# A change to a kernel

A Trainium2 kernel in raw Bass. Each change is traced through the code before it is run; then its result is given, and at the end why.

## The inputs

From the reference program:

~~~python
kernel_name = 'mk_dlrm_tower_d1_rec_r8_e531a7'
~~~

The reference program's inputs, by name, type and shape:

~~~text
dense_ctx: float32 [512, 16]
ids: int32 [512, 39]
tbl_0: float32 [1250, 16]
tbl_1: float32 [12500, 16]
tbl_2: float32 [1250, 16]
tbl_3: float32 [1000, 16]
tbl_4: float32 [125000, 16]
tbl_5: float32 [1000, 16]
tbl_6: float32 [12500, 16]
tbl_7: float32 [12500, 16]
tbl_8: float32 [1000, 16]
tbl_9: float32 [1250, 16]
tbl_10: float32 [12500, 16]
tbl_11: float32 [1250, 16]
tbl_12: float32 [1000, 16]
tbl_13: float32 [1250, 16]
tbl_14: float32 [1000, 16]
tbl_15: float32 [1000, 16]
tbl_16: float32 [12500, 16]
tbl_17: float32 [1250, 16]
tbl_18: float32 [12500, 16]
tbl_19: float32 [1250, 16]
tbl_20: float32 [125000, 16]
tbl_21: float32 [1000, 16]
tbl_22: float32 [1000, 16]
tbl_23: float32 [12500, 16]
tbl_24: float32 [1000, 16]
tbl_25: float32 [1250, 16]
tbl_26: float32 [1250, 16]
tbl_27: float32 [1250, 16]
tbl_28: float32 [12500, 16]
tbl_29: float32 [12500, 16]
tbl_30: float32 [12500, 16]
tbl_31: float32 [125000, 16]
tbl_32: float32 [12500, 16]
tbl_33: float32 [12500, 16]
tbl_34: float32 [12500, 16]
tbl_35: float32 [125000, 16]
tbl_36: float32 [1000, 16]
tbl_37: float32 [125000, 16]
tbl_38: float32 [12500, 16]
W_top1: float32 [400, 512]
b_top1: float32 [512]
W_top2: float32 [512, 256]
b_top2: float32 [256]
W_top3: float32 [256, 1]
L0_rec_f0: float32 [1521, 128]
L0_rec_f1: float32 [4992, 128]
L0_rec_f2: float32 [4992, 128]
~~~

## The kernel

This version passes the check below. Parts that the changes do not touch are left out, as marked.

~~~python
from contextlib import ExitStack
import numpy as np
import concourse.bass as bass
from concourse import mybir
F32 = mybir.dt.float32
F32R = mybir.dt.float32r
I32 = mybir.dt.int32
ALU = mybir.AluOpType
ACT = mybir.ActivationFunctionType
AX_X = mybir.AxisListType.X
B = 512
F = 39
D = 16
M = 128
P = 128
FEATURES = 3 * M + 16
H1, H2 = 512, 256
COLS = 512
BLK = 8
GROUPS = B // P
TPG = 4
TILES = GROUPS * TPG
NBLK = COLS // P
LO = 64
KX = LO + F
FS = F + 1
SMALL = 14
ROWS = 125
CHUNKS = 10
FG = 10
ROT = 4
SPLIT = 4
C0 = 7
# ... lines 34 to 36 left out
NSEL = FG + 1 + C0
SEL_COLS = NSEL * P + FS
SEL_FROM = FG * P
REPS = 1 + C0
Z_RING = 4
FPB = 4
BANKS = 10
SLOTS = NBLK * BANKS
# ... lines 45 to 49 left out
B_STEP = 4
PROD_LAG = 1
HIGH_LAG = 2
LOW_LAG = 3
CONTRACT_LAG = 7
X1_AT = 35
S_LAG = 16
# ... lines 57 to 69 stand in the diff
    return n % BANKS in BY_ACT
def act_banks(n):
    return n // BANKS * len(BY_ACT) + sum(1 for j in BY_ACT if j <= n % BANKS)
def dve_terms(n):
    per_block = sum(len(fields_of(j)) for j in range(BANKS) if j not in BY_ACT)
# ... lines 75 to 80 stand in the diff
def small_fields(tables):
    return sorted(range(len(tables)), key=lambda f: tables[f].shape[0])[:SMALL]
def gathers_at(t, s):
    if t < 2:
        at = t * SLOTS + s
        lo, hi = (FIRST_GATHERS + (F - FIRST_GATHERS) * x // (2 * SLOTS - 4) for x in (at, at + 1))
        return 1, range(min(lo, F), min(hi, F))
    g = 2 + (t - 2) // TPG
    at = (t - 2) % TPG * SLOTS + s
    lo, hi = (F * x // (TPG * SLOTS - 4) for x in (at, at + 1))
    return g, range(min(lo, F), min(hi, F)) if g < GROUPS else range(0)
def cross_network(nc, ids, ids_small, row_numbers, small_tables, tables, w0a, w0b, w1, w1_w, w2, wt1, bt1, wt2, bt2, wt3, dense_t, selectors, identity, mask8, out):
    with ExitStack() as ctx:
        def sb(name, shape, dt=F32):
            return ctx.enter_context(nc.sbuf_tensor(name, shape, dt))
        def ps(name, shape):
            return ctx.enter_context(nc.psum_tensor(name, shape, F32))
        def sem(name):
            return ctx.enter_context(nc.semaphore(name))
        w1_hi = sb("w1_hi", [P, F, M], F32R)
        w1_lo = sb("w1_lo", [P, F, M], F32R)
        w0_hi = sb("w0_hi", [P, C0, M], F32R)
        w0_lo = sb("w0_lo", [P, C0, M], F32R)
        w2_sb = sb("w2_sb", [P, F, M])
        wt1_sb = sb("wt1_sb", [P, 4, H1])
        wt2_sb = sb("wt2_sb", [P, H1 // P, H2])
        wt3_sb = sb("wt3_sb", [P, H2 // P])
        bt1_sb = sb("bt1_sb", [P, H1 // P])
        bt2_sb = sb("bt2_sb", [P, H2 // P])
        sel = sb("sel", [P, SEL_COLS - SEL_FROM], F32R)
        ident = sb("ident", [P, P])
# ... lines 112 to 117 stand in the diff
        x0_three = sb("x0_three", [P, COLS])
        x0_rows = sb("x0_rows", [P, 2, TPG * NBLK, FS])
# ... lines 120 to 127 stand in the diff
        sum2 = sb("sum2", [P, 2 * M])
        x2_sb = sb("x2_sb", [P, 2, M])
        diag = sb("diag", [P, NBLK, BLK, FS])
        s_sb = sb("s_sb", [P, FS, P])
        r1_sb = sb("r1_sb", [P, 2, P])
        r2_sb = sb("r2_sb", [P, P])
        r3_sb = sb("r3_sb", [P, P])
        dense_sb = sb("dense_sb", [16, B])
        h1_sb = sb("h1_sb", [P, H1 // P, P])
        h2_sb = sb("h2_sb", [P, H2 // P, P])
        y_sb = sb("y_sb", [1, B])
        w1_raw = s_sb[:, 0:F, :]
# ... lines 140 to 161 stand in the diff
        weights_in = sem("weights_in")
        w1_in = sem("w1_in")
        top_in = sem("top_in")
        w2_in = sem("w2_in")
# ... lines 166 to 171 stand in the diff
        small_hi = sem("small_hi")
        small_lo = sem("small_lo")
        w0_sum = sem("w0_sum")
        sel_in = sem("sel_in")
        w0_hi_in = sem("w0_hi_in")
        w0_lo_in = sem("w0_lo_in")
        w1_hi_in = sem("w1_hi_in")
        w1_lo_in = sem("w1_lo_in")
        gathered = [sem(f"gathered_{i}") for i in range(GROUPS)]
        prep_t = sem("prep_t")
        cols_hi = sem("cols_hi")
        cols_lo = sem("cols_lo")
        rows_t = sem("rows_t")
        rows_in = sem("rows_in")
        rep_ready = sem("rep_ready")
        three_in = sem("three_in")
# ... lines 188 to 193 stand in the diff
        r1_in = sem("r1_in")
        y_ready = sem("y_ready")
        terms_in = sem("terms_in")
        y_act = sem("y_act")
        four_in = sem("four_in")
        two_in = sem("two_in")
        x2_in = sem("x2_in")
# ... lines 201 to 208 left out
        h2_in = sem("h2_in")
        o_ready = sem("o_ready")
        o_in = sem("o_in")
        y_out = sem("y_out")
        small = small_fields(tables)
        others = [f for f in range(F) if f not in small]
        block = ctx.enter_context(nc.Block())
# ... lines 216 to 222 stand in the diff
            sp.dma_start(sel_raw, selectors[:, SEL_FROM:SEL_COLS]).then_inc(weights_in, 16)
            sp.dma_start(w0a_raw, w0a).then_inc(weights_in, 16)
            sp.dma_start(w0b_raw, w0b).then_inc(weights_in, 16)
            sp.dma_start(ident[:, :], identity[:, 0:P]).then_inc(weights_in, 16)
            sp.dma_start(mask_sb[:, :], mask8).then_inc(weights_in, 16)
            for a in range(4):
                for j in range(4):
# ... lines 230 to 236 stand in the diff
            sp.dma_start(wt3_sb[:, :], wt3).then_inc(top_in, 16)
# ... lines 238 to 246 stand in the diff
        @block.gpsimd
        def _(pool):
            def gather(g, f):
                pool.indirect_dma_start(
                    out=emb[:, g % 2, f, :], out_offset=None, in_=tables[f][:, :],
                    in_offset=bass.IndirectOffsetOnAxis(ap=ids_sb[:, g, f:f + 1], axis=0),
                ).then_inc(gathered[g], 16)
            def low_part(u, c):
                n = C0 * u + c
                pool.wait_ge(z_hi_in, n + 1)
                if n >= Z_RING:
                    pool.wait_ge(z_done, n - Z_RING + 1)
                pool.tensor_tensor(z_lo[:, n % Z_RING, :], z[:, n % Z_RING, :], z_hi[:, n % Z_RING, :].bitcast(F32),
                                   ALU.subtract).then_inc(z_lo_in, 1)
            def fold_scaled(k):
                pool.wait_ge(y_act, act_banks(BANKS * k + BANKS - 1))
                pool.tensor_tensor(sum4[:, :], scaled[:, k % 2, 0, :], scaled[:, k % 2, 1, :],
                                   ALU.add).then_inc(four_in, 1)
                pool.wait_ge(four_in, k + 1)
                pool.tensor_tensor(sum2[:, :], sum4[:, 0:2 * M], sum4[:, 2 * M:4 * M], ALU.add).then_inc(two_in, 1)
            def finish_x2(k):
# ... lines 268 to 270 left out
                                   ALU.add).then_inc(two_in, 1)
                if k >= 2:
                    pool.wait_ge(s_ready, k - 1)
                pool.wait_ge(two_in, 2 * k + 2)
                pool.tensor_tensor(x2_sb[:, k % 2, :], sum2[:, 0:M], sum2[:, M:2 * M], ALU.add).then_inc(x2_in, 1)
            pool.wait_ge(ids_in, 16)
            for f in others:
# ... lines 278 to 287 stand in the diff
                    if j == BY_ACT[-1] + 1:
                        fold_scaled(k)
                    if j == 0 and k > 0:
                        finish_x2(k - 1)
                    c = s - LOW_LAG - B_AT
                    if t + 1 < TILES and c >= 0 and c % B_STEP == 0 and c // B_STEP < C0:
                        low_part(t + 1, c // B_STEP)
# ... lines 295 to 323 stand in the diff
                    act.wait_ge(prod, C0 * u)
                copy(x0_three[:, :], rep[:, :]).then_inc(three_in, 1)
            def high_part(u, c):
                n = C0 * u + c
                act.wait_ge(prod, n + 1)
                if n >= Z_RING:
                    act.wait_ge(z_done, n - Z_RING + 1)
                copy(z_hi[:, n % Z_RING, :], z[:, n % Z_RING, :]).then_inc(z_hi_in, 1)
            def x1_high(u):
                act.wait_ge(z_done, C0 * u + C0)
                if u >= 2:
                    act.wait_ge(y_ready, SLOTS * (u - 1))
                copy(x1_hi[:, u % 2, :], acc0[:, :]).then_inc(x1_hi_in, 1)
            def scale_bank(n):
# ... lines 338 to 342 left out
                for i, f in enumerate(fields_of(j)):
                    done = act.activation(scaled[:, k % 2, BY_ACT.index(j), i * M:(i + 1) * M],
                                          y2[n % RING][:, i * M:(i + 1) * M], ACT.Copy,
                                          scale=x0_rows[:, t // TPG % 2, k % (TPG * NBLK), f:f + 1])
                done.then_inc(y_act, 1)
            def s_out(k):
                act.wait_ge(s_ready, k + 1)
                at = BLK * (k % (TPG * NBLK))
                if at == 0 and k > 0:
                    act.wait_ge(r3_ready, k // (TPG * NBLK))
                copy(s_sb[:, :, at:at + BLK],
                     side[:, 0:BLK * FS].rearrange("p (b f) -> p f b", f=FS)).then_inc(s_in, 1)
            def r2_out(g):
                act.wait_ge(s_in, (g + 1) * TPG * NBLK)
                if g > 0:
                    act.wait_ge(h1_ready, g)
                copy(r2_sb[:, :], s_sb[:, F, :])
            def r3_out(g):
                act.wait_ge(r3_ready, g + 1)
                copy(r3_sb[:, :], side[:, 0:P]).then_inc(r3_in, 1)
            def h1_out(g):
                act.wait_ge(h1_ready, g + 1)
                for c in range(H1 // P):
                    done = act.activation(h1_sb[:, c, :], side[:, c * P:(c + 1) * P], ACT.Relu, bias=bt1_sb[:, c:c + 1])
                done.then_inc(h1_in, 1)
            def h2_out(g):
                act.wait_ge(h2_ready, g + 1)
                for c in range(H2 // P):
                    done = act.activation(h2_sb[:, c, :], side[:, c * P:(c + 1) * P], ACT.Relu, bias=bt2_sb[:, c:c + 1])
                done.then_inc(h2_in, 1)
            def y_out_of(g):
# ... lines 374 to 380 stand in the diff
            copy(sel[:, :], sel_raw).then_inc(sel_in, 1)
# ... lines 382 to 399 stand in the diff
                    n = t * SLOTS + s
                    if by_act(n):
                        scale_bank(n)
                    if t + 1 < TILES:
                        if s == A_AT + 1:
                            three(t + 1)
                        c = s - HIGH_LAG - B_AT
                        if c >= 0 and c % B_STEP == 0 and c // B_STEP < C0:
                            high_part(t + 1, c // B_STEP)
                        if s == X1_AT:
                            x1_high(t + 1)
                    k = s_block_at(t, s - 1)
                    if k is not None:
# ... lines 413 to 418 stand in the diff
                        if s - 1 in R_AT:
                            rows(g + 1, R_AT.index(s - 1))
                    if q == 0 and t > 0:
                        if s == L3_AT + L3_SLOTS:
                            r3_out(g - 1)
                        if s == H1_AT + 4:
                            h1_out(g - 1)
# ... lines 426 to 429 left out
            for k in range(LAST_BLOCKS, BLOCKS):
                s_out(k)
            r2_out(GROUPS - 1)
            r3_out(GROUPS - 1)
            h1_out(GROUPS - 1)
            h2_out(GROUPS - 1)
# ... lines 436 to 455 stand in the diff
                if u >= 2:
                    dve.wait_ge(y_ready, SLOTS * (u - 1))
                dve.tensor_tensor(x1_lo[:, u % 2, :], acc0[:, :], x1_hi[:, u % 2, :].bitcast(F32),
                                  ALU.subtract).then_inc(x1_lo_in, 1)
            def sum_x1(u):
                if u >= 2 * TPG and u % TPG == 0:
                    dve.wait_ge(h1_ready, u // TPG - 1)
                at = 2 * NBLK * TPG * (u % TPG)
                dve.tensor_reduce(r1_sb[:, u // TPG % 2, at:at + NBLK * BLK].rearrange("p (k b) -> p k b", b=BLK),
                                  acc0[:, :].rearrange("p (k d b) -> p k b d", d=D, b=BLK),
                                  AX_X, ALU.add).then_inc(r1_in, 1)
            def add_bank(n):
# ... lines 468 to 474 left out
                for i, f in enumerate(fields_of(j)):
                    x0_f = x0_rows[:, t // TPG % 2, k % (TPG * NBLK), f:f + 1]
                    part = acc[:, k % 2, (in_block + i) % 2, :]
                    term = y2[n % RING][:, i * M:(i + 1) * M]
                    if in_block + i < 2:
                        dve.tensor_scalar(part, term, x0_f, None, ALU.mult).then_inc(terms_in, 1)
                    else:
# ... lines 482 to 488 stand in the diff
                row = NBLK * (t % TPG) + at
                dve.tensor_tensor(diag[:, at:at + n, :, :],
                                  x0_rows[:, t // TPG % 2, row:row + n, None, :].to_broadcast([P, n, BLK, FS]),
                                  mask_sb[:, None, :, None].to_broadcast([P, n, BLK, FS]),
# ... lines 493 to 532 stand in the diff
                g, q = t // TPG, t % TPG
                for s in range(SLOTS):
                    n = t * SLOTS + s
                    if not by_act(n):
                        add_bank(n)
                    if t + 1 < TILES:
                        c = s - PROD_LAG - B_AT
                        if c >= 0 and c % B_STEP == 0 and c // B_STEP < C0:
                            product(t + 1, c // B_STEP)
                        if s == X1_AT + 1:
                            x1_low(t + 1)
                        if s == X1_AT + 2:
                            sum_x1(t + 1)
                    if s in DIAG_AT:
                        spread_rows(t, DIAG_AT.index(s))
                    if q == 2 and g + 1 < GROUPS and s - 2 in T_AT:
# ... lines 549 to 563 stand in the diff
                which = (SEL_A if c < 0 else SEL_B + c) - FG
                at = u % TPG * COLS
                pe.matmul(rep_bank(u, c)[:, :], sel[0:KX, which * P:(which + 1) * P],
                          x0_cols[:, u // TPG % 2, at:at + COLS], start=True, stop=True).then_inc(rep_ready, 1)
            def contract(u, c):
                n = C0 * u + c
                s = n % Z_RING
                if c == 0 and u > 0:
                    pe.wait_ge(r1_in, u)
# ... lines 573 to 579 stand in the diff
                t = k // NBLK
                if n >= RING and by_act(n - RING):
                    pe.wait_ge(y_act, act_banks(n - RING))
                elif n >= RING:
                    pe.wait_ge(terms_in, dve_terms(n - RING))
                if n % SLOTS == 0:
# ... lines 586 to 588 left out
                cols = slice(k % NBLK * P, k % NBLK * P + P)
                dst = y2[n % RING][:, 0:len(f) * M]
                hi = w1_hi[:, f[0]:f[-1] + 1, :].rearrange("p f m -> p (f m)")
                lo = w1_lo[:, f[0]:f[-1] + 1, :].rearrange("p f m -> p (f m)")
                pe.matmul(dst, x1_hi[:, t % 2, cols], hi, start=True, stop=False)
                pe.matmul(dst, x1_hi[:, t % 2, cols], lo, start=False, stop=False)
                pe.matmul(dst, x1_lo[:, t % 2, cols], hi, start=False, stop=True).then_inc(y_ready, 1)
            def s_block(k):
                pe.wait_ge(x2_in, k + 1)
                pe.wait_ge(diag_in, k // 2 + 1)
                pe.matmul(side[:, 0:BLK * FS], x2_sb[:, k % 2, :],
                          diag[:, k % NBLK, :, :].rearrange("p b f -> p (b f)"),
                          start=True, stop=True).then_inc(s_ready, 1)
            def layer3(g, fields):
                if fields[0] == 0:
                    pe.wait_ge(s_in, (g + 1) * TPG * NBLK)
                    pe.wait_ge(w2_in, 16)
                    if g > 0:
                        pe.wait_ge(r3_in, g)
                for f in fields:
                    mm = pe.matmul(side[:, 0:P], w2_sb[:, f, :], s_sb[:, f, :], start=f == 0, stop=f == F - 1)
                if fields[-1] == F - 1:
                    mm.then_inc(r3_ready, 1)
            def top1(g, c):
                if c == 0:
                    pe.wait_ge(r3_in, g + 1)
                    pe.wait_ge(r1_in, TPG * (g + 1))
                    pe.wait_ge(top_in, 112)
                cut = slice(c * P, (c + 1) * P)
                for i, x in enumerate((r1_sb[:, g % 2, :], r2_sb[:, :], r3_sb[:, :])):
                    pe.matmul(side[:, cut], wt1_sb[:, i, cut], x, start=i == 0, stop=False)
                mm = pe.matmul(side[:, cut], wt1_sb[0:16, 3, cut], dense_sb[:, g * P:(g + 1) * P], start=False, stop=True)
                if c == H1 // P - 1:
                    mm.then_inc(h1_ready, 1)
            def top2(g, c):
                if c == 0:
                    pe.wait_ge(h1_in, g + 1)
                cut = slice(c * P, (c + 1) * P)
                for i in range(H1 // P):
                    mm = pe.matmul(side[:, cut], wt2_sb[:, i, cut], h1_sb[:, i, :], start=i == 0, stop=i == 3)
                if c == H2 // P - 1:
                    mm.then_inc(h2_ready, 1)
            def top3(g):
                pe.wait_ge(h2_in, g + 1)
                for i in range(H2 // P):
                    mm = pe.matmul(side[0:1, 0:P], wt3_sb[:, i:i + 1], h2_sb[:, i, :], start=i == 0, stop=i == 1)
# ... lines 635 to 677 stand in the diff
                    layer2(t * SLOTS + s)
                    if t + 1 < TILES:
# ... lines 680 to 687 stand in the diff
                            c = c // B_STEP
                            if c == 0:
                                pe.wait_ge(three_in, t + 2)
                            else:
                                pe.wait_ge(prod, C0 * (t + 1) + c)
                            replicate(t + 1, c)
                        c = s - CONTRACT_LAG - B_AT
                        if c >= 0 and c % B_STEP == 0 and c // B_STEP < C0:
                            contract(t + 1, c // B_STEP)
                    k = s_block_at(t, s)
                    if k is not None:
                        if q == 0 and s == S_LAG and t > 0:
                            pe.wait_ge(r3_in, g)
                        elif q == 0 and s == S_LAG + BANKS and t > 0:
                            pe.wait_ge(h2_in, g)
# ... lines 703 to 718 stand in the diff
                            if i == 0:
                                pe.wait_ge(gathered[g + 1], 16 * F)
                                pe.wait_ge(s_in, NBLK * t)
# ... lines 722 to 738 stand in the diff
                            layer3(g - 1, range(F * at // L3_SLOTS, F * (at + 1) // L3_SLOTS))
                        if 0 <= s - H1_AT < 4:
                            if s == H1_AT:
                                pe.wait_ge(s_in, NBLK * t + 1)
                            top1(g - 1, s - H1_AT)
                        if 0 <= s - H2_AT < 2:
# ... lines 745 to 758 left out
def selector_matrices():
    s = np.zeros((F + 1, SEL_COLS), np.float32)
# ... lines 761 to 767 left out
    for c in range(C0):
# ... lines 769 to 772 left out
    for f in range(FS):
        s[f, NSEL * P + f] = 1.0
    full = np.zeros((P, SEL_COLS), np.float32)
    full[0:F + 1] = s
    full[LO:LO + F] = s[0:F]
    return full
def kernel(**inputs):
    import concourse.bacc as bacc
    from concourse.bass_utils import run_bass_kernel_spmd
    f0 = np.asarray(inputs["L0_rec_f0"]).reshape(F, F, M)
    f1 = np.asarray(inputs["L0_rec_f1"]).reshape(F, M, M)
    f2 = np.asarray(inputs["L0_rec_f2"]).reshape(F, M, M)
    w0a = np.zeros((P, C0, M), np.float32)
    w0b = np.zeros((P, C0, M), np.float32)
    for c in range(C0):
# ... lines 788 to 794 left out
    w1 = np.zeros((P, FG * SPLIT, M), np.float32)
    w1_w = np.zeros((P, FG, M), np.float32)
    for g in range(FG):
        for j in range(4):
            if 4 * g + j < F:
                for r in range(ROT):
                    at = 32 * ((j + r) % 4)
                    dst = w1[:, SPLIT * g + r] if r < SPLIT else w1_w[:, g]
                    dst[32 * j:32 * j + 32] = f1[4 * g + j, at:at + 32]
    position = np.arange(P)
    tables = [np.asarray(inputs[f"tbl_{f}"]) for f in range(F)]
    small = small_fields(tables)
    small_tables = np.zeros((ROWS, SMALL, CHUNKS, D), np.float32)
    for i, f in enumerate(small):
        small_tables[:, i, 0:tables[f].shape[0] // ROWS] = tables[f].reshape(-1, ROWS, D).transpose(1, 0, 2)
    ids_small = np.ascontiguousarray(np.asarray(inputs["ids"]).T[small, 0:P])
    row_numbers = (np.arange(CHUNKS)[None, :] * ROWS + np.arange(ROWS)[:, None]).astype(np.float32)
    mask8 = (position[:, None] % BLK == np.arange(BLK)[None, :]).astype(np.float32)
    arrays = {
        "ids": np.asarray(inputs["ids"]),
        "ids_small": ids_small, "row_numbers": row_numbers, "small_tables": small_tables,
        **{f"tbl_{f}": np.asarray(inputs[f"tbl_{f}"]) for f in range(F)},
        "w0a": w0a, "w0b": w0b, "w1": w1, "w1_w": w1_w,
        "w2": np.ascontiguousarray(f2.transpose(1, 0, 2)),
# ... lines 819 to 832 left out
    cross_network(nc, ap["ids"], ap["ids_small"], ap["row_numbers"], ap["small_tables"], [ap[f"tbl_{f}"] for f in range(F)], ap["w0a"], ap["w0b"], ap["w1"], ap["w1_w"], ap["w2"],
# ... lines 834 to 837 left out
~~~

## The check

Each version is built for the chip and then run in the instruction-level simulator with its race detector on. The run must end, and the outputs must be finite and agree with the reference within bounds. A version can fail by a data race, a semaphore race, a deadlock, NaN or inf, wrong values, a read of memory that it has not written, or a refusal by the build. The simulator fills memory that was never written with NaN and refuses most reads of bytes that still belong to an earlier tile.

## Change 1, to the kernel above

~~~diff
--- before.py
+++ after.py
@@ -57,13 +57,20 @@
 LAST_BLOCKS = (TILES * SLOTS - 2 - S_LAG) // BANKS + 1
 T_AT = (8, 11, 18, 21)
 R_AT = (28, 31)
+FIRST_R_AT = (2, 6)
 DIAG_AT = (2, 12)
 L3_AT = 7
 L3_SLOTS = 9
 H1_AT = 18
 H2_AT = 23
 Y_AT = 29
-FIRST_GATHERS = 13
+FIRST_GATHERS = 9
+EARLY_GATHERS = 5
+CHOSEN = 4
+FOUND = 4
+PARTS_AT = F * M - SMALL * CHUNKS * 2 * D
+W1_CUTS = (0, 8, 14, 20, 26, F)
+W1_FROM = 10
 def fields_of(j):
     return range(FPB * j, min(FPB * j + FPB, F))
 def by_act(n):
@@ -75,6 +82,15 @@
     return n // BANKS * per_block + sum(len(fields_of(j)) for j in range(n % BANKS + 1) if j not in BY_ACT)
 def b_slot(c):
     return B_AT + B_STEP * c
+def prepared(g):
+    return 1 + 4 * (g + 1)
+def rows_made(g):
+    return 1 + 2 * (g + 1)
+FIRST_ROWS = ((0, 4), (4, 12), (12, 16))
+def low_by_dve(n):
+    return 0 < n < C0 and n % 2 == 1
+def lows(n, dve):
+    return sum(1 for m in range(n + 1) if low_by_dve(m) == dve)
 def s_block_at(t, s):
     k = t * SLOTS + s - S_LAG
     return k // BANKS if k >= 0 and k % BANKS == 0 else None
@@ -112,6 +128,7 @@
         mask_sb = sb("mask_sb", [P, BLK])
         numbers = sb("numbers", [P, CHUNKS])
         tick = sb("tick", [1, 1])
+        ones = sb("ones", [1, P], F32R)
         ids_sb = sb("ids_sb", [P, GROUPS, F], I32)
         emb = sb("emb", [P, 2, F, D])
         x0_cols = sb("x0_cols", [KX, 2, TPG * COLS], F32R)
@@ -120,8 +137,8 @@
         z = sb("z", [P, Z_RING, COLS])
         z_parts = sb("z_parts", [P, 2, Z_RING, COLS], F32R)
         z_hi, z_lo = z_parts[:, 0], z_parts[:, 1]
-        x1_hi = sb("x1_hi", [P, 2, COLS], F32R)
-        x1_lo = sb("x1_lo", [P, 2, COLS], F32R)
+        x1_parts = sb("x1_parts", [P, 2, 2, COLS], F32R)
+        x1_hi, x1_lo = x1_parts[:, 0], x1_parts[:, 1]
         acc = sb("acc", [P, 2, 2, M])
         scaled = sb("scaled", [P, 2, len(BY_ACT), FPB * M])
         sum4 = sb("sum4", [P, FPB * M])
@@ -140,22 +157,23 @@
         z_flat = z[:, :, :].rearrange("p a n -> p (a n)")
         w0a_raw = z_flat[:, 0:C0 * M].rearrange("p (c m) -> p c m", c=C0)
         w0b_raw = z_flat[:, C0 * M:2 * C0 * M].rearrange("p (c m) -> p c m", c=C0)
-        w0_raw = diag[:, :, :, :].rearrange("p a b f -> p (a b f)")[:, 0:C0 * M].rearrange("p (c m) -> p c m", c=C0)
-        sel_raw = scaled[:, :, :, :].rearrange("p a b n -> p (a b n)")[:, 0:SEL_COLS - SEL_FROM]
+        w0_raw = x0_rows[:, :, :, :].rearrange("p a b f -> p (a b f)")[:, 0:C0 * M].rearrange("p (c m) -> p c m", c=C0)
+        sel_raw = diag[:, :, :, :].rearrange("p a b f -> p (a b f)")[:, 0:SEL_COLS - SEL_FROM]
+        ids_row = scaled[:, :, :, :].rearrange("p a b n -> p (a b n)")[0:1, 0:SMALL * P].bitcast(I32)
+        ids_real_row = x0_cols[0:1, 0, 0:SMALL * P]
         w2_flat = w2_sb[:, :, :].rearrange("p f m -> p (f m)")
-        small_ids = w2_flat[:, 0:SMALL * P].rearrange("p (s b) -> p s b", b=P)
-        small_rows = w2_flat[:, SMALL * P:SMALL * P + SMALL * CHUNKS * D].rearrange(
-            "p (s c d) -> p s c d", c=CHUNKS, d=D)
-        ids_spread = wt1_sb[:, :, :].rearrange("p a b -> p (a b)")[:, 0:SMALL * P].bitcast(I32).rearrange(
-            "p (s b) -> p s b", b=P)
-        small_parts = w1_lo[:, :, :].rearrange("p f m -> p (f m)")[:, 0:SMALL * CHUNKS * 2 * D].rearrange(
+        small_rows = w2_flat[:, 0:SMALL * CHUNKS * D].rearrange("p (s c d) -> p s c d", c=CHUNKS, d=D)
+        small_parts = w1_lo[:, :, :].rearrange("p f m -> p (f m)")[:, PARTS_AT:].rearrange(
             "p (s c d) -> p s c d", c=CHUNKS, d=2 * D)
-        chosen = z_parts[:, :, :, :].rearrange("p a b n -> p (a b n)")[:, 0:3 * CHUNKS * P].rearrange(
-            "p (a c b) -> p a c b", c=CHUNKS, b=P)
+        z_chosen = z_parts[:, :, :, :].rearrange("p a b n -> p (a b n)")
+        x1_chosen = x1_parts[:, :, :, :].rearrange("p a b n -> p (a b n)")
+        chosen = [ap[:, at:at + CHUNKS * P].rearrange("p (c b) -> p c b", b=P)
+                  for ap, at in ((z_chosen, 0), (z_chosen, CHUNKS * P), (z_chosen, 2 * CHUNKS * P), (x1_chosen, 0))]
         y2 = [ps(f"y2_{i}", [P, COLS]) for i in range(RING)]
         rep = ps("rep", [P, COLS])
         acc0 = ps("acc0", [P, COLS])
         side = ps("side", [P, COLS])
+        ids_banks = [rep, acc0, side, y2[4]]
         ids_in = sem("ids_in")
         small_in = sem("small_in")
         tables_in = sem("tables_in")
@@ -166,6 +184,8 @@
         blank = sem("blank")
         nearly = sem("nearly")
         ids_real = sem("ids_real")
+        ones_in = sem("ones_in")
+        ids_spread = sem("ids_spread")
         is_row = sem("is_row")
         looked_up = sem("looked_up")
         small_done = sem("small_done")
@@ -188,6 +208,7 @@
         prod = sem("prod")
         z_hi_in = sem("z_hi_in")
         z_lo_in = sem("z_lo_in")
+        z_lo_dve = sem("z_lo_dve")
         z_done = sem("z_done")
         x1_hi_in = sem("x1_hi_in")
         x1_lo_in = sem("x1_lo_in")
@@ -216,7 +237,7 @@
         @block.sync
         def _(sp):
             sp.dma_start(ids_sb[:, :, :], ids.rearrange("(g p) f -> p g f", p=P)).then_inc(ids_in, 16)
-            sp.dma_start(ids_spread, ids_small.partition_broadcast(P)).then_inc(small_in, 16)
+            sp.dma_start(ids_row, ids_small.rearrange("s b -> (s b)")[None, :]).then_inc(small_in, 16)
             sp.dma_start(numbers[0:ROWS, :], row_numbers).then_inc(small_in, 16)
             for rows in (slice(0, 112), slice(112, ROWS)):
                 sp.dma_start(small_rows[rows], small_tables[rows]).then_inc(tables_in, 16)
@@ -230,7 +251,8 @@
                     r, n = (a - j) % 4, (F - j + 3) // 4
                     sp.dma_start(w1_raw[32 * a:32 * a + 32, j:F:4, :],
                                  w1[32 * j:32 * j + 32, r:SPLIT * (n - 1) + r + 1:SPLIT, :]).then_inc(w1_in, 16)
-            sp.wait_ge(ids_real, 1)
+            sp.wait_ge(looked_up, SMALL)
+            sp.dma_start(w2_sb[:, :, :], w2).then_inc(w2_in, 16)
             sp.dma_start(wt1_sb[:, 0:3, :], wt1[0:3 * P, :].rearrange("(c p) n -> p c n", p=P)).then_inc(top_in, 16)
             sp.dma_start(wt1_sb[0:16, 3, :], wt1[3 * P:FEATURES, :]).then_inc(top_in, 16)
             sp.dma_start(wt2_sb[:, :, :], wt2.rearrange("(c p) n -> p c n", p=P)).then_inc(top_in, 16)
@@ -238,9 +260,6 @@
             sp.dma_start(bt1_sb[:, :], bt1).then_inc(top_in, 16)
             sp.dma_start(bt2_sb[:, :], bt2).then_inc(top_in, 16)
             sp.dma_start(dense_sb[:, :], dense_t).then_inc(top_in, 16)
-            sp.wait_ge(is_row, SMALL)
-            sp.wait_ge(small_lo, 1)
-            sp.dma_start(w2_sb[:, :, :], w2).then_inc(w2_in, 16)
             sp.wait_ge(o_in, GROUPS)
             sp.dma_start(out.rearrange("b o -> o b"), y_sb[:, :]).then_inc(y_out, 16)
             sp.wait_ge(y_out, 16)
@@ -278,10 +297,13 @@
                 if f == others[-5]:
                     pool.memset(tick[:, :], 0.0).then_inc(nearly, 1)
                 gather(0, f)
-            for f in range(FIRST_GATHERS):
+            for f in range(EARLY_GATHERS):
                 gather(1, f)
             for c in range(C0):
-                low_part(0, c)
+                if not low_by_dve(c):
+                    low_part(0, c)
+            for f in range(EARLY_GATHERS, FIRST_GATHERS):
+                gather(1, f)
             for t in range(TILES):
                 for s in range(SLOTS):
                     k, j = NBLK * t + s // BANKS, s % BANKS
@@ -295,29 +317,40 @@
                     g, fields = gathers_at(t, s)
                     for f in fields:
                         if g >= 2 and f == 0:
-                            pool.wait_ge(prep_t, 4 * (g - 1))
+                            pool.wait_ge(prep_t, prepared(g - 2))
                         gather(g, f)
             finish_x2(BLOCKS - 1)
         def block_view(ap):
             return ap.rearrange("p (k d b) -> p d k b", d=D, b=BLK)
-        def prep_bank(g, dq):
-            return y2[dq] if g == 0 else side
-        def rows_bank(g, i):
-            return (acc0, y2[4])[i] if g == 0 else side
+        def rest_bank(dq):
+            return (side, y2[4])[dq % 2]
         def rep_bank(u, c):
             return y2[c % 4] if u == 0 and c >= 0 else rep
         @block.scalar
         def _(act):
             def copy(dst, src):
                 return act.activation(dst, src, ACT.Copy)
+            def first_columns_hi():
+                act.wait_ge(prep_t, 1)
+                copy(block_view(x0_cols[0:F, 0, 0:COLS]),
+                     side[0:F, :].rearrange("p (d k b) -> p d k b", d=D, b=BLK)).then_inc(cols_hi, 1)
+            def rest_columns_hi(dq):
+                act.wait_ge(prep_t, dq + 2)
+                copy(block_view(x0_cols[0:F, 0, COLS:])[:, 4 * dq:4 * dq + 4],
+                     rest_bank(dq)[0:F, 0:4 * 96].rearrange("p (d k b) -> p d k b", d=4, b=BLK)).then_inc(cols_hi, 1)
             def columns_hi(g, dq):
-                act.wait_ge(prep_t, g * 4 + dq + 1)
+                act.wait_ge(prep_t, prepared(g - 1) + dq + 1)
                 copy(block_view(x0_cols[0:F, g % 2, :])[:, 4 * dq:4 * dq + 4],
-                     prep_bank(g, dq)[0:F, :].rearrange("p (d k b) -> p d k b", d=4, b=BLK)).then_inc(cols_hi, 1)
+                     side[0:F, :].rearrange("p (d k b) -> p d k b", d=4, b=BLK)).then_inc(cols_hi, 1)
+            def first_rows(i):
+                act.wait_ge(rows_t, i + 1)
+                a, b = FIRST_ROWS[i]
+                copy(x0_rows[:, 0, a:b, :],
+                     (y2[4] if i == 0 else side)[:, 0:(b - a) * FS].rearrange("p (k f) -> p k f", f=FS)).then_inc(rows_in, 1)
             def rows(g, i):
-                act.wait_ge(rows_t, g * 2 + i + 1)
+                act.wait_ge(rows_t, rows_made(g - 1) + i + 1)
                 copy(x0_rows[:, g % 2, 8 * i:8 * i + 8, :],
-                     rows_bank(g, i)[:, 0:8 * FS].rearrange("p (k f) -> p k f", f=FS)).then_inc(rows_in, 1)
+                     side[:, 0:8 * FS].rearrange("p (k f) -> p k f", f=FS)).then_inc(rows_in, 1)
             def three(u):
                 act.wait_ge(rep_ready, REPS * u + 1)
                 if u > 0:
@@ -374,7 +407,7 @@
                 act.wait_ge(o_ready, g + 1)
                 copy(y_sb[:, g * P:(g + 1) * P], side[0:1, 0:P]).then_inc(o_in, 1)
             act.wait_ge(small_in, 32)
-            copy(small_ids, ids_spread).then_inc(ids_real, 1)
+            copy(ids_real_row, ids_row).then_inc(ids_real, 1)
             act.wait_ge(tables_in, 32)
             copy(small_parts[0:ROWS, :, :, 0:D], small_rows[0:ROWS]).then_inc(small_hi, 1)
             act.wait_ge(weights_in, 80)
@@ -382,18 +415,18 @@
             act.wait_ge(w0_sum, 1)
             copy(w0_hi[:, :, :], w0_raw).then_inc(w0_hi_in, 1)
             act.wait_ge(w1_in, 256)
-            copy(w1_hi[:, :, :], w1_raw).then_inc(w1_hi_in, 1)
+            for a, b in zip(W1_CUTS, W1_CUTS[1:]):
+                cut = slice(a, b)
+                copy(w1_hi[:, cut, :], w1_raw[:, cut, :]).then_inc(w1_hi_in, 1)
             act.wait_ge(blank, 1)
-            for dq in range(4):
-                columns_hi(0, dq)
+            first_columns_hi()
             three(0)
-            for i in range(2):
-                rows(0, i)
+            first_rows(0)
             for c in range(C0):
                 high_part(0, c)
-            act.wait_ge(w0_lo_in, 1)
+                if c >= 3:
+                    rest_columns_hi(c - 3)
             x1_high(0)
-            act.wait_ge(w1_lo_in, 1)
             for t in range(TILES):
                 g, q = t // TPG, t % TPG
                 for s in range(SLOTS):
@@ -413,6 +446,8 @@
                         s_out(k)
                         if k % (TPG * NBLK) == TPG * NBLK - 1:
                             r2_out(k // (TPG * NBLK))
+                    if t == 0 and s - 1 in FIRST_R_AT:
+                        first_rows(1 + FIRST_R_AT.index(s - 1))
                     if q == 2 and g + 1 < GROUPS:
                         if s - 1 in T_AT:
                             columns_hi(g + 1, T_AT.index(s - 1))
@@ -436,20 +471,38 @@
             y_out_of(GROUPS - 1)
         @block.vector
         def _(dve):
+            def first_columns_lo():
+                dve.wait_ge(cols_hi, 1)
+                dve.tensor_tensor(block_view(x0_cols[LO:LO + F, 0, 0:COLS]),
+                                  side[0:F, :].rearrange("p (d k b) -> p d k b", d=D, b=BLK),
+                                  block_view(x0_cols[0:F, 0, 0:COLS].bitcast(F32)), ALU.subtract).then_inc(cols_lo, 1)
+            def rest_columns_lo(dq):
+                dve.wait_ge(cols_hi, dq + 2)
+                d = slice(4 * dq, 4 * dq + 4)
+                dve.tensor_tensor(block_view(x0_cols[LO:LO + F, 0, COLS:])[:, d],
+                                  rest_bank(dq)[0:F, 0:4 * 96].rearrange("p (d k b) -> p d k b", d=4, b=BLK),
+                                  block_view(x0_cols[0:F, 0, COLS:].bitcast(F32))[:, d],
+                                  ALU.subtract).then_inc(cols_lo, 1)
             def columns_lo(g, dq):
-                dve.wait_ge(cols_hi, g * 4 + dq + 1)
+                dve.wait_ge(cols_hi, prepared(g - 1) + dq + 1)
                 d = slice(4 * dq, 4 * dq + 4)
                 dve.tensor_tensor(block_view(x0_cols[LO:LO + F, g % 2, :])[:, d],
-                                  prep_bank(g, dq)[0:F, :].rearrange("p (d k b) -> p d k b", d=4, b=BLK),
+                                  side[0:F, :].rearrange("p (d k b) -> p d k b", d=4, b=BLK),
                                   block_view(x0_cols[0:F, g % 2, :].bitcast(F32))[:, d],
                                   ALU.subtract).then_inc(cols_lo, 1)
+            def low_part(c):
+                dve.wait_ge(z_hi_in, c + 1)
+                dve.tensor_tensor(z_lo[:, c % Z_RING, :], z[:, c % Z_RING, :], z_hi[:, c % Z_RING, :].bitcast(F32),
+                                  ALU.subtract).then_inc(z_lo_dve, 1)
             def product(u, c):
                 n = C0 * u + c
                 dve.wait_ge(rep_ready, REPS * u + c + 2)
                 if c == 0:
                     dve.wait_ge(three_in, u + 1)
                 if n >= Z_RING:
-                    dve.wait_ge(z_lo_in, n - Z_RING + 1)
+                    dve.wait_ge(z_lo_in, lows(n - Z_RING, False))
+                    if n < C0 + Z_RING:
+                        dve.wait_ge(z_lo_dve, lows(n - Z_RING, True))
                 dve.tensor_tensor(z[:, n % Z_RING, :], rep_bank(u, c)[:, :], x0_three[:, :], ALU.mult).then_inc(prod, 1)
             def x1_low(u):
                 dve.wait_ge(x1_hi_in, u + 1)
@@ -482,7 +535,7 @@
                         dve.wait_ge(terms_in, first + i - 1)
                         dve.scalar_tensor_tensor(part, term, x0_f, part, ALU.mult, ALU.add).then_inc(terms_in, 1)
             def spread_rows(t, half):
-                dve.wait_ge(rows_in, 2 * (t // TPG) + 2)
+                dve.wait_ge(rows_in, rows_made(t // TPG) if t else 1)
                 n, at = NBLK // 2, NBLK // 2 * half
                 if t > 0:
                     dve.wait_ge(s_ready, NBLK * (t - 1) + at + n)
@@ -493,40 +546,60 @@
                                   ALU.mult).then_inc(diag_in, 1)
             def choose(i):
                 n = tables[small[i]].shape[0] // ROWS
-                if i > 2:
-                    dve.wait_ge(looked_up, i - 2)
-                dve.tensor_tensor(chosen[0:ROWS, i % 3, 0:n, :], small_ids[0:ROWS, i, None, :].to_broadcast([ROWS, n, P]),
+                if i % 4 == 0:
+                    dve.wait_ge(ids_spread, i // 4 + 1)
+                if i >= CHOSEN:
+                    dve.wait_ge(looked_up, i - CHOSEN + 1)
+                at = i % 4 * P
+                dve.tensor_tensor(chosen[i % CHOSEN][0:ROWS, 0:n, :],
+                                  ids_banks[i // 4][0:ROWS, None, at:at + P].to_broadcast([ROWS, n, P]),
                                   numbers[0:ROWS, 0:n, None].to_broadcast([ROWS, n, P]),
                                   ALU.is_equal).then_inc(is_row, 1)
             def add_parts(i):
                 dve.wait_ge(looked_up, i + 1)
-                dve.tensor_reduce(emb[:, 0, small[i], :], y2[i % 3][:, 0:2 * D].rearrange("p (h d) -> p d h", h=2),
+                dve.tensor_reduce(emb[:, 0, small[i], :], y2[i % FOUND][:, 0:2 * D].rearrange("p (h d) -> p d h", h=2),
                                   AX_X, ALU.add).then_inc(small_done, 1)
+            def second_filter_low(i):
+                cut = slice(W1_CUTS[i], W1_CUTS[i + 1])
+                dve.wait_ge(w1_hi_in, i + 1)
+                dve.wait_ge(looked_up, -(-(W1_CUTS[i + 1] * M - PARTS_AT) // (CHUNKS * 2 * D)))
+                dve.tensor_tensor(w1_lo[:, cut, :], w1_raw[:, cut, :], w1_hi[:, cut, :].bitcast(F32),
+                                  ALU.subtract).then_inc(w1_lo_in, 1)
+            dve.memset(ones[:, :].bitcast(F32), 1.0).then_inc(ones_in, 1)
             dve.memset(x0_cols[32:LO, :, :].bitcast(F32), 1.0).then_inc(blank, 1)
-            dve.wait_ge(ids_real, 1)
-            choose(0)
-            choose(1)
+            dve.wait_ge(small_in, 32)
+            for i in range(CHOSEN):
+                choose(i)
             dve.wait_ge(small_hi, 1)
             dve.tensor_tensor(small_parts[0:ROWS, :, :, D:2 * D], small_rows[0:ROWS],
-                              small_parts[0:ROWS, :, :, 0:D].bitcast(F32),
-                              ALU.subtract).then_inc(small_lo, 1)
-            choose(2)
-            for i in range(3, SMALL):
+                              small_parts[0:ROWS, :, :, 0:D].bitcast(F32), ALU.subtract).then_inc(small_lo, 1)
+            for i in range(CHOSEN, SMALL):
                 choose(i)
-                add_parts(i - 3)
-                if i == 8:
+                add_parts(i - CHOSEN)
+                if i == CHOSEN + 1:
                     dve.wait_ge(weights_in, 80)
                     dve.tensor_tensor(w0_raw, w0a_raw, w0b_raw, ALU.add).then_inc(w0_sum, 1)
-            for i in range(SMALL - 3, SMALL):
+                if i == CHOSEN + 3:
+                    dve.wait_ge(w0_hi_in, 1)
+                    dve.tensor_tensor(w0_lo[:, :, :], w0_raw, w0_hi[:, :, :].bitcast(F32),
+                                      ALU.subtract).then_inc(w0_lo_in, 1)
+                if i >= W1_FROM:
+                    second_filter_low(i - W1_FROM)
+            for i in range(SMALL - CHOSEN, SMALL):
                 add_parts(i)
-            dve.wait_ge(w0_hi_in, 1)
-            dve.tensor_tensor(w0_lo[:, :, :], w0_raw, w0_hi[:, :, :].bitcast(F32), ALU.subtract).then_inc(w0_lo_in, 1)
-            dve.wait_ge(w1_hi_in, 1)
-            dve.tensor_tensor(w1_lo[:, :, :], w1_raw, w1_hi[:, :, :].bitcast(F32), ALU.subtract).then_inc(w1_lo_in, 1)
-            for dq in range(4):
-                columns_lo(0, dq)
-            for c in range(C0):
+            second_filter_low(len(W1_CUTS) - 2)
+            first_columns_lo()
+            for c in range(4):
                 product(0, c)
+                if low_by_dve(c - 1):
+                    low_part(c - 1)
+            low_part(3)
+            for c in range(4, C0):
+                product(0, c)
+                rest_columns_lo(c - 4)
+                if low_by_dve(c):
+                    low_part(c)
+            rest_columns_lo(3)
             x1_low(0)
             sum_x1(0)
             for t in range(TILES):
@@ -549,15 +622,23 @@
                         columns_lo(g + 1, T_AT.index(s - 2))
         @block.tensor
         def _(pe):
+            def first_columns_t():
+                for d in range(D):
+                    mm = pe.matmul(side[0:F, 32 * d:32 * d + 32], emb[:, 0, :, d], ident[:, 0:32], start=True, stop=True)
+                mm.then_inc(prep_t, 1)
+            def rest_columns_t(dq):
+                for i in range(4):
+                    mm = pe.matmul(rest_bank(dq)[0:F, i * 96:(i + 1) * 96], emb[:, 0, :, 4 * dq + i], ident[:, 32:P],
+                                   start=True, stop=True)
+                mm.then_inc(prep_t, 1)
             def columns_t(g, dq):
                 for i in range(4):
-                    mm = pe.matmul(prep_bank(g, dq)[0:F, i * P:(i + 1) * P], emb[:, g % 2, :, 4 * dq + i], ident[:, :],
+                    mm = pe.matmul(side[0:F, i * P:(i + 1) * P], emb[:, g % 2, :, 4 * dq + i], ident[:, :],
                                    start=True, stop=True)
                 mm.then_inc(prep_t, 1)
-            def rows_of(g, i):
-                for k in range(8):
-                    at = (8 * i + k) * P
-                    mm = pe.matmul(rows_bank(g, i)[:, k * FS:(k + 1) * FS], x0_cols[:, g % 2, at:at + P],
+            def rows_of(g, bank, a, b):
+                for k in range(a, b):
+                    mm = pe.matmul(bank[:, (k - a) * FS:(k - a + 1) * FS], x0_cols[:, g % 2, k * P:(k + 1) * P],
                                    sel[0:KX, NSEL * P - SEL_FROM:SEL_COLS - SEL_FROM], start=True, stop=True)
                 mm.then_inc(rows_t, 1)
             def replicate(u, c):
@@ -573,7 +654,10 @@
                 pe.wait_ge(z_hi_in, n + 1)
                 pe.matmul(acc0[:, :], w0_hi[:, c, :], z_hi[:, s, :], start=c == 0, stop=False)
                 pe.matmul(acc0[:, :], w0_lo[:, c, :], z_hi[:, s, :], start=False, stop=False)
-                pe.wait_ge(z_lo_in, n + 1)
+                if low_by_dve(n):
+                    pe.wait_ge(z_lo_dve, lows(n, True))
+                else:
+                    pe.wait_ge(z_lo_in, lows(n, False))
                 pe.matmul(acc0[:, :], w0_hi[:, c, :], z_lo[:, s, :], start=False, stop=c == C0 - 1).then_inc(z_done, 1)
             def layer2(n):
                 k, j = n // BANKS, n % BANKS
@@ -635,43 +719,52 @@
                 mm.then_inc(o_ready, 1)
             def keep_warm(n):
                 for _ in range(n):
-                    pe.matmul(acc0[:, :], sel[0:KX, 0:P], sel[0:KX, P:P + COLS], start=True, stop=True)
+                    pe.matmul(rep[:, :], sel[0:KX, 0:P], sel[0:KX, P:P + COLS], start=True, stop=True)
+            pe.wait_ge(ones_in, 1)
+            pe.wait_ge(ids_real, 1)
+            for a in range(0, SMALL, 4):
+                n = min(4, SMALL - a) * P
+                pe.matmul(ids_banks[a // 4][:, 0:n], ones[:, :], ids_real_row[:, a * P:a * P + n],
+                          start=True, stop=True).then_inc(ids_spread, 1)
             pe.wait_ge(small_lo, 1)
             for i, f in enumerate(small):
                 n = tables[f].shape[0] // ROWS
                 pe.wait_ge(is_row, i + 1)
-                if i > 2:
-                    pe.wait_ge(small_done, i - 2)
+                if i >= FOUND:
+                    pe.wait_ge(small_done, i - FOUND + 1)
                 for c in range(n):
-                    mm = pe.matmul(y2[i % 3][:, 0:2 * D], chosen[0:ROWS, i % 3, c, :], small_parts[0:ROWS, i, c, :],
-                                   start=c == 0, stop=c == n - 1)
+                    mm = pe.matmul(y2[i % FOUND][:, 0:2 * D], chosen[i % CHOSEN][0:ROWS, c, :],
+                                   small_parts[0:ROWS, i, c, :], start=c == 0, stop=c == n - 1)
                 mm.then_inc(looked_up, 1)
             pe.wait_ge(weights_in, 80)
             pe.wait_ge(sel_in, 1)
             pe.wait_ge(nearly, 1)
-            keep_warm(16)
+            keep_warm(8)
             pe.wait_ge(gathered[0], 16 * (F - SMALL))
             pe.wait_ge(small_done, SMALL)
-            for dq in range(4):
-                columns_t(0, dq)
-            keep_warm(6)
-            pe.wait_ge(cols_hi, 4)
-            pe.wait_ge(cols_lo, 4)
+            first_columns_t()
+            keep_warm(4)
+            pe.wait_ge(cols_hi, 1)
+            pe.wait_ge(cols_lo, 1)
             replicate(0, -1)
             for c in range(4):
                 replicate(0, c)
-            rows_of(0, 0)
-            rows_of(0, 1)
+            rows_of(0, y2[4], *FIRST_ROWS[0])
             pe.wait_ge(w0_hi_in, 1)
             pe.wait_ge(w0_lo_in, 1)
-            pe.wait_ge(rows_in, 2)
             for c in range(C0):
                 if c + 4 < C0:
                     pe.wait_ge(prod, c + 1)
                     replicate(0, c + 4)
                 contract(0, c)
-            pe.wait_ge(w1_hi_in, 1)
-            pe.wait_ge(w1_lo_in, 1)
+                if 1 <= c <= 4:
+                    if c == 2:
+                        pe.wait_ge(rows_in, 1)
+                    elif c > 2:
+                        pe.wait_ge(cols_lo, c - 1)
+                    rest_columns_t(c - 1)
+            pe.wait_ge(w1_hi_in, len(W1_CUTS) - 1)
+            pe.wait_ge(w1_lo_in, len(W1_CUTS) - 1)
             for t in range(TILES):
                 g, q = t // TPG, t % TPG
                 for s in range(SLOTS):
@@ -680,8 +773,8 @@
                         if s == A_AT:
                             if t > 0:
                                 pe.wait_ge(prod, C0 * (t + 1))
-                            pe.wait_ge(cols_lo, 4 * ((t + 1) // TPG) + 4)
-                            pe.wait_ge(cols_hi, 4 * ((t + 1) // TPG) + 4)
+                            pe.wait_ge(cols_lo, prepared((t + 1) // TPG))
+                            pe.wait_ge(cols_hi, prepared((t + 1) // TPG))
                             replicate(t + 1, -1)
                         c = s - B_AT
                         if c >= 0 and c % B_STEP == 0 and c // B_STEP < C0:
@@ -703,16 +796,24 @@
                         elif q == 0 and s == S_LAG + 2 * BANKS and t > 0:
                             pe.wait_ge(o_in, g)
                         elif q == 2 and s == S_LAG and g + 1 < GROUPS:
-                            pe.wait_ge(cols_lo, 4 * (g + 1) + 2)
+                            pe.wait_ge(cols_lo, prepared(g) + 2)
                         elif q == 2 and s == S_LAG + BANKS and g + 1 < GROUPS:
-                            pe.wait_ge(cols_lo, 4 * (g + 1) + 4)
+                            pe.wait_ge(cols_lo, prepared(g + 1))
                         elif q == 2 and s == S_LAG + 2 * BANKS and g + 1 < GROUPS:
-                            pe.wait_ge(rows_in, 2 * (g + 1) + 2)
+                            pe.wait_ge(rows_in, rows_made(g + 1))
                         elif k > 0:
                             pe.wait_ge(s_in, k)
                         else:
-                            pe.wait_ge(rows_in, 2)
+                            pe.wait_ge(rows_in, len(FIRST_ROWS))
                         s_block(k)
+                    if t == 0 and s in FIRST_R_AT:
+                        i = 1 + FIRST_R_AT.index(s)
+                        if i == 1:
+                            pe.wait_ge(cols_hi, prepared(0))
+                            pe.wait_ge(cols_lo, prepared(0))
+                        else:
+                            pe.wait_ge(rows_in, i)
+                        rows_of(0, side, *FIRST_ROWS[i])
                     if q == 2 and g + 1 < GROUPS:
                         if s in T_AT:
                             i = T_AT.index(s)
@@ -722,17 +823,17 @@
                             elif i == 2:
                                 pe.wait_ge(s_in, NBLK * t + 1)
                             else:
-                                pe.wait_ge(cols_lo, 4 * (g + 1) + i)
+                                pe.wait_ge(cols_lo, prepared(g) + i)
                             columns_t(g + 1, i)
                         if s in R_AT:
                             i = R_AT.index(s)
                             if i == 0:
                                 pe.wait_ge(s_in, NBLK * t + 2)
-                                pe.wait_ge(cols_hi, 4 * (g + 1) + 4)
-                                pe.wait_ge(cols_lo, 4 * (g + 1) + 4)
+                                pe.wait_ge(cols_hi, prepared(g + 1))
+                                pe.wait_ge(cols_lo, prepared(g + 1))
                             else:
-                                pe.wait_ge(rows_in, 2 * (g + 1) + 1)
-                            rows_of(g + 1, i)
+                                pe.wait_ge(rows_in, rows_made(g) + 1)
+                            rows_of(g + 1, side, 8 * i, 8 * i + 8)
                     if q == 0 and t > 0:
                         at = s - L3_AT
                         if 0 <= at < L3_SLOTS:
~~~

### Trace

1. The diff, in order.
- Constants: FIRST_GATHERS 13→9; EARLY_GATHERS, CHOSEN, FOUND, W1_CUTS, PARTS_AT and FIRST_R_AT are new.
- Counting helpers: `prepared`, `rows_made`, `low_by_dve`, `lows`.
- Buffers: new `ones`. x1_hi and x1_lo become views of `x1_parts`. w0_raw moves to x0_rows, sel_raw to diag, the ids to a row in scaled and x0_cols, and small_parts to the end of w1_lo. `chosen` has four slots.
- PSUM: `ids_banks` = rep, acc0, side, y2[4].
- Semaphores: ones_in, ids_spread, z_lo_dve.
- SP: one-row ids DMA; w2 after `looked_up` 14.
- Pool: even low parts only for tile 0; prep_t targets renumbered.
- ACT: group 0 columns and rows in pieces; w1_hi in five cuts; two waits removed.
- DVE: choose reads PSUM; w0_lo and w1_lo moved earlier; DVE makes low parts 1, 3, 5.
- PE: ids broadcast matmuls, keep_warm on rep, split prep, renumbered waits.

2. Do the views fit? NSEL = 10+1+7 = 18, so sel_raw is 18·128+40−1280 = 1064 elements, and diag has 4·8·40 = 1280. w0_raw is 896 against x0_rows' 1280. ids_row is 1792, and `scaled` holds at least 2048 because slots 0 and 1 are both indexed. ids_real_row is 1792 of 2048 columns. Three chosen slots take 3840 of z_parts' 4096; the fourth takes 1280 of x1_parts' 2048. SBUF grows by 512 bytes for `ones`; the visible tensors come to about 200,000 bytes with three ACT banks, against about 208 KiB.

3. Ids broadcast. ACT waits `small_in` 32, which only the full two DMAs give, then writes partition 0 of x0_cols. The blank memset covers partitions 32:64, so it is disjoint. PE waits ones_in and ids_real, then does K=1 matmuls with N = 512, 512, 512, 256, one bank each. The values stay below 1250, eleven bits, which the rounded F32R format should hold exactly; the Trainium skill does not give its width. choose(0), (4), (8), (12) wait ids_spread 1, 2, 3, 4. The tensor_tensor has one PSUM input and one SBUF input, which is legal.

4. Lookup ring. y2[0..3] hold results and y2[4] holds ids, so no bank is shared. PE item 4 waits small_done 1 and is_row 5. DVE choose(4) waits looked_up 1, then add_parts(0) waits looked_up 1 and gives small_done 1. Item 13 needs small_done 10, which add_parts(9) gives after choose(13). There is no cycle.

5. Does w1_lo overwrite tables still in use? PARTS_AT = 4992−4480 = 512, with 320 elements per table. The cuts end at 1024, 1792, 2560, 3328 and 4992, so the waits are 2, 4, 7, 9, 14. Element 1023 lies in table 1 (832..1151), covered by 2. Element 2559 lies in table 6, covered by 7. At i=10..13 those counts are reachable, and the last cut runs after all choose calls. w1_hi_in needs w1_in, whose DMAs stand before SP's wait on `looked_up`, so SP cannot block it.

6. w0 chain. DVE sums at i=5, ACT copies w0_hi, and DVE forms w0_lo at i=7. ACT's `w0_sum` wait comes after small_hi, so PE lookups continue. Could first_rows(0) overwrite w0_raw before w0_lo reads it? It waits rows_t 1. PE gives that after `cols_lo` 1, and DVE's cols_lo comes after w0_lo, whose later waits order it. sel_raw in diag is read by ACT before rows_in 1, which the first spread_rows waits for. w2's DMA waits looked_up 14; PE got there through small_lo, and DVE through small_hi, so both readers of small_rows are finished.

7. keep_warm on rep: PE has passed is_row 14, so all reads of the id banks are over. No reader of rep appears before replicate(0,−1). The same fact clears side, acc0 and y2[4].

8. Group 0 prep. first_columns_t fills 16·32 = 512 columns of side; the view (d k b) has k=4, matching x0_cols 0:512. The rest uses 4·96 columns with k=12, matching COLS: = 1536. Bank reuse: rest 0 in side follows cols_lo 1; rest 1 in y2[4] waits rows_in 1; rest 2 waits cols_lo 2 (rest 0 read); rest 3 waits cols_lo 3 (rest 1 read). Each lo follows its hi through cols_hi, so both readers are covered.

9. Deadlock in the prologue? PE c=1 needs z_lo_dve 1, given by low_part(1) after product 2, which needs only rep_ready 4. PE c=3 needs cols_lo 2: DVE does product 4 (rep_ready 6, z_lo_in 1), then rest lo 0, which needs ACT rest hi 0 after high 3; prep_t 2 came at c=1. PE c=4 needs z_hi_in 5 and cols_lo 3; ACT high 4 needs prod 5 and z_done 1, then rest hi 1 has prep_t 3. PE c=5 needs low_part(5), after rest lo 1. PE c=6 needs high 6, behind rest hi 2 with prep_t 4, given at c=3. All close.

10. low_part(5) on DVE has no z_done wait, yet it overwrites z_lo slot 1, which contract(0,1) reads. It waits z_hi_in 6, and high_part(5) waited `z_done, n - Z_RING + 1` = 2. That closes it.

11. Ring counts for z: n=4 asks z_lo_in 1 and dve 0; n=5 asks 1 and 1; n=6 asks 2 and 1; n=7 asks 2 and 2; n=10 asks 4 and 3; n=11 asks only z_lo_in 5, namely pool's 0, 2, 4, 6, 7. Each semaphore has one incrementing engine, so no other increment can satisfy the wait. Contract n=7 waits lows = 5, consistent.

12. Main loop start. layer2(4) writes y2[4] with n < RING; has rest 3 been read? At s=2 PE waits cols_hi and cols_lo `prepared(0)` = 5, before s=4. Banks y2[0..3] were read by products 0..6, complete before contract 6. rows_of into side: s=2 after count 5, s=6 after rows_in 2, s_block(0) at s=16 after rows_in 3. ACT makes these at its slots 3 and 7. PE's `layer2` at slot 6 needs only bank 1 evacuated.

13. Tile 0's scalings read x0_rows 0:4. Lines of scale_bank and add_bank are left out, but y_ready follows PE's `rows_in` 1 at c=2. Tile 1 reads rows 4..7, after PE's waits of 2 and 3. spread_rows(0) touches only rows 0:4.

14. Later groups. prepared = 5, 9, 13, 17 and rows_made = 3, 5, 7, 9. columns_hi(1,0) waits 6; columns_t i=3 waits cols_lo 8; R_AT second waits rows_in 4; s=36 waits 5. Gather 2 reuses emb half 0 after prep_t 5. gathers_at starts at FIRST_GATHERS 9, and 5+4 gathers were issued.

15. The removed ACT waits: w1_raw lives in s_sb, first rewritten by s_out after s_ready, and PE waited w1_lo_in 5 before any layer2. Weighing all, no fault was found. The riskiest new access is DVE's early write of w1_lo over small_parts, closed by the looked_up wait in `second_filter_low`; the remaining doubt is unseen lines and F32R exactness. The forecast is a pass.

Verdict before the run: it passes the check (chance of passing: 87 in 100).

### Result

The version passed the check. It also gave the right result on a Trainium2 chip.

## Why change 1 passed

A near version read memory that it had not written, or went out of bounds:

~~~text
RuntimeError: Attempt to read data for sbuf tensor z (id: 27) accessed memory that's partially uninitialized
~~~

From that version to this one:

~~~diff
--- before.py
+++ after.py
@@ -89,5 +89,5 @@
 FIRST_ROWS = ((0, 4), (4, 12), (12, 16))
 def low_by_dve(n):
-    return n < C0 and n % 2 == 1
+    return 0 < n < C0 and n % 2 == 1
 def lows(n, dve):
     return sum(1 for m in range(n + 1) if low_by_dve(m) == dve)
~~~

The easiest break was the first trip of DVE's new product loop. There `if low_by_dve(c - 1):` is asked about −1. Python gives `-1 % 2 == 1`, so parity alone accepts it. The lower bound in `return 0 < n < C0 and n % 2 == 1` refuses it, and the first odd low part is `low_part(1)`, after product 2.

The near version lacks `0 <`, so `low_part(-1)` is issued after product 0. Its `dve.wait_ge(z_hi_in, c + 1)` asks for 0 and holds nothing back. `c % Z_RING` is 3, so it reads `z` slot 3, elements 1536 to 2047, before product 3 writes it. The raw filters `w0a_raw` and `w0b_raw` filled only elements 0 to 1791 of `z`, so 1792 to 2047 were never written. That fits the message, which names tensor `z` and says "partially uninitialized". The message names no instruction; the pair is inferred from the one differing line.

The rule comes from the code and the check: a helper asked about an index before the first must refuse it, since the modulo turns it into a valid slot. `lows` starts at 0, so its counts do not differ between the versions.

The trace in hindsight. The forecast was right. Steps 9 to 11 carried it: the prologue's waits, `z_done` 2 before slot 1 is rewritten, and the ring counts all recount correctly, as do the cuts in step 5. The most delicate place was not tested: step 9 starts at "low_part(1) after product 2" and never evaluates `low_by_dve(-1)` on trip 0, where the lower bound decides. Step 13 rests partly on left-out lines of `scale_bank` and `add_bank`; step 3 left open whether ids pass F32R exactly. The pass, in the simulator and on the chip, settles both for these inputs. Step 6's "whose later waits order it" names no wait.

To carry over. When a loop gains a call that trails by one index behind a parity test, evaluate the test on the first trip: in Python −1 is odd, and the modulo turns it into a valid ring slot that may hold unwritten data.
